# A change to a kernel

A Trainium2 kernel in raw Bass. Each change is traced through the code before it is run; then its result is given, and at the end why.

## The inputs

From the reference program:

~~~python
kernel_name = 'mk_gnn_preln_d1_gnn_r32_d316df'
_drawn_inputs = setup_inputs
def setup_inputs(seed: int=0):
    np.random.seed(seed)
    _w = jnp.asarray
    def _rec_inputs():
        import jax
        import jax.numpy as jnp
        _gk = jax.random.key(seed)
        x = -0.0009044 + 1 * jax.random.normal(jax.random.fold_in(_gk, 1), (3125, 16), jnp.float32)
        src = jax.random.randint(jax.random.fold_in(_gk, 2), (100000,), 0, 3125, jnp.int32)
        dst = jnp.minimum((3125 * jax.random.uniform(jax.random.fold_in(_gk, 3), (100000,)) ** 2.0).astype(jnp.int32), 99999)
        _o = jnp.argsort(dst, stable=True)
        src = src[_o]
        dst = dst[_o]
        edge_attr_8 = 0.000398945 + 1.00003 * jax.random.normal(jax.random.fold_in(_gk, 11), (100000, 8), jnp.float32)
        return (x, src, dst, edge_attr_8)
    x, src, dst, edge_attr_8 = _rec_inputs()
    def _L0_gnn_setup():
        import jax, jax.numpy as jnp
        import numpy as np
        N_NODES = 3125
        N_EDGES = 25000
        IN_C = 16
        OUT_C = 16
        EDGE_DIM = 8
        HIDDEN = 64
        def _layernorm(h, w, b, eps=1e-05):
            mu = jnp.mean(h, axis=-1, keepdims=True)
            var = jnp.mean(jnp.square(h - mu), axis=-1, keepdims=True)
            return (h - mu) * jax.lax.rsqrt(var + eps) * w + b
        key = jax.random.key(seed)
        ks = jax.random.split(key, 12)
        x = jax.random.normal(ks[0], (N_NODES, IN_C), dtype=jnp.float32)
        edge_index = jax.random.randint(ks[1], (2, N_EDGES), 0, N_NODES, dtype=jnp.int64)
        edge_attr = jax.random.normal(ks[2], (N_EDGES, EDGE_DIM), dtype=jnp.float32)
        s1 = 1.0 / np.sqrt(EDGE_DIM)
        s2 = 1.0 / np.sqrt(HIDDEN)
        s3 = 1.0 / np.sqrt(IN_C)
        W1 = jax.random.uniform(ks[3], (EDGE_DIM, HIDDEN), jnp.float32, -s1, s1)
        b1 = jax.random.uniform(ks[4], (HIDDEN,), jnp.float32, -s1, s1)
        W2 = jax.random.uniform(ks[5], (HIDDEN, OUT_C * IN_C), jnp.float32, -s2, s2)
        b2 = jax.random.uniform(ks[6], (OUT_C * IN_C,), jnp.float32, -s2, s2)
        root = jax.random.uniform(ks[7], (IN_C, OUT_C), jnp.float32, -s3, s3)
        bias = jnp.zeros((OUT_C,), jnp.float32)
        ln_w = jnp.ones((OUT_C,), jnp.float32)
        ln_b = jnp.zeros((OUT_C,), jnp.float32)
        return {'x': x, 'edge_index': edge_index, 'edge_attr': edge_attr, 'W1': W1, 'b1': b1, 'W2': W2, 'b2': b2, 'root': root, 'bias': bias, 'ln_w': ln_w, 'ln_b': ln_b}
    _L0_gnn_all = _L0_gnn_setup()
    _L0_gnn_in = {k: v for k, v in _L0_gnn_all.items() if k in ('W1', 'b1', 'W2', 'b2', 'root', 'bias', 'ln_w', 'ln_b')}
    del _L0_gnn_all
    return {'x': x, 'src': src, 'dst': dst, 'edge_attr_8': edge_attr_8, 'L0_gnn_W1': _L0_gnn_in['W1'], 'L0_gnn_b1': _L0_gnn_in['b1'], 'L0_gnn_W2': _L0_gnn_in['W2'], 'L0_gnn_b2': _L0_gnn_in['b2'], 'L0_gnn_root': _L0_gnn_in['root'], 'L0_gnn_bias': _L0_gnn_in['bias'], 'L0_gnn_ln_w': _L0_gnn_in['ln_w'], 'L0_gnn_ln_b': _L0_gnn_in['ln_b']}
def setup_inputs(seed=0):
    import zlib
    import numpy as np
    out = dict(_drawn_inputs(seed))
    spreads = {'L0_gnn_bias': (0.0, 0.1), 'L0_gnn_ln_w': (1.0, 0.2), 'L0_gnn_ln_b': (0.0, 0.1)}
    factors = {}
    for name, (base, spread) in spreads.items():
        noise = np.random.default_rng([zlib.crc32(name.encode()), seed]).standard_normal(out[name].shape)
        drawn = base * np.exp(spread * noise) if base else spread * noise
        out[name] = jnp.asarray(drawn.astype(out[name].dtype))
    for name, factor in factors.items():
        out[name] = (out[name] * factor).astype(out[name].dtype)
    return out
~~~

## The kernel

This version passes the check below.

~~~python
import concourse.bass as bass
from concourse import mybir
from contextlib import ExitStack
P = 128
N_NODES = 3125
N_EDGES = 100000
C = 16
ED = 8
HID = 64
HALVES = P // HID
TILES = 4
GE = TILES * P
HE = GE // HALVES
NG = -(-N_EDGES // GE)
WINS = -(-N_NODES // P)
SUMS = WINS * P
PAD_DST = SUMS
PICKS = (1, 1, 1, 1, 1, 1, 1, 2)
PAIR = 2
BUFS = 8
PAIRS = BUFS // PAIR
CYCLE = len(PICKS) // PAIR
AHEAD = 3
SPAN = 40
MC = 2 * C + 1
BANK = 512
LOW = 256
CHUNKS = LOW // P
HIGHS = -(-N_NODES // LOW)
SCALE = 2.0 ** 13
FLOOR = -8.0
EPS = 1e-5
def gnn_layer(nc, x, edge_t, edge_nodes, pick_src, dst_rows, w1_rows, w2_rows, root_rows, close_rows, rows,
              x_table, span_table, out):
    fp32, i32, fp16, u8 = mybir.dt.float32, mybir.dt.int32, mybir.dt.float16, mybir.dt.uint8
    ALU, ACT, AX = mybir.AluOpType, mybir.ActivationFunctionType, mybir.AxisListType
    PAIRS_ALL = NG // PAIR
    FULL = N_NODES // P
    REST = N_NODES - FULL * P
    KC = P // C
    CH = -(-WINS // KC)
    EROWS = HALVES * ED + 1
    AC = C + 1
    with ExitStack() as ctx:
        def sb(name, shape, dt=fp32):
            return ctx.enter_context(nc.sbuf_tensor(name, shape, dt))
        def ps(name, shape):
            return ctx.enter_context(nc.psum_tensor(name, shape, fp32))
        def sem(name):
            return ctx.enter_context(nc.semaphore(name))
        def fetched(b):
            return TILES - PICKS[b % len(PICKS)]
        def picks_before(b):
            return sum(PICKS[i % len(PICKS)] for i in range(b - b % PAIR, b))
        def pair_picks(q):
            return sum(PICKS[i % len(PICKS)] for i in range(q * PAIR, (q + 1) * PAIR))
        x_in = sb("x_in", [P, WINS, C])
        xh = sb("xh", [P, WINS, C])
        xh_b = sb("xh_b", [P, WINS, C])
        sq = sb("sq", [P, WINS, C])
        cen = sb("cen", [P, WINS, C])
        root_part = sb("root_part", [P, WINS, C])
        stat = sb("stat", [P, 3, WINS])
        one = sb("one", [P, 1])
        eps = sb("eps", [P, 1])
        warm = sb("warm", [P, 1])
        row_params = sb("row_params", [P, 3, C])
        ident = sb("ident", [P, P])
        root_diag = sb("root_diag", [P, P])
        close = sb("close", [MC, AC])
        xT = sb("xT", [P, CH, P])
        node_i = sb("node_i", [P, SUMS], i32)
        dst_sb = sb("dst_sb", [PAIRS_ALL, 2, GE], i32)
        span_f = sb("span_f", [PAIRS_ALL, 2, 2], i32)
        span_w = sb("span_w", [PAIRS_ALL, 2, PAIR], i32)
        spans = sb("spans", [1, NG * 2], i32)
        w1_diag = sb("w1_diag", [P, P])
        w2_diag = sb("w2_diag", [P, HALVES * C * C])
        xh_scaled = sb("xh_scaled", [P, WINS, C])
        pick_hi = sb("pick_hi", [P, CHUNKS, C, HIGHS], fp16)
        pick_lo = sb("pick_lo", [P, CHUNKS, C, HIGHS], fp16)
        lower_f = sb("lower_f", [HIGHS, C, HIGHS])
        lower = sb("lower", [HIGHS, C, HIGHS], fp16)
        minus_i = sb("minus_i", [P, CHUNKS], i32)
        minus = sb("minus", [P, CHUNKS])
        tiny = sb("tiny", [P, 1])
        ea = [sb(f"ea{i}", [P, PAIR, HE]) for i in range(PAIRS)]
        nodes = [sb(f"nodes{i}", [P, 2, PAIR, TILES], i32) for i in range(PAIRS)]
        mx = [sb(f"mx{i}", [P, TILES, MC]) for i in range(BUFS)]
        pick_ix = [sb(f"pick_ix{i}", [P, pair_picks(i) * P], i32) for i in range(PAIRS)]
        most = max(pair_picks(q) for q in range(PAIRS)) * P
        low_away = sb("low_away", [P, CHUNKS, most], fp16)
        high_away = sb("high_away", [HIGHS, most], fp16)
        low_hot = [sb(f"low_hot{i}", [P, CHUNKS, pair_picks(i) * P], fp16) for i in range(PAIRS)]
        high_hot = [sb(f"high_hot{i}", [HIGHS, pair_picks(i) * P], fp16) for i in range(PAIRS)]
        hT = [sb(f"hT{i}", [P, HE]) for i in range(2)]
        prod = [sb(f"prod{i}", [P, TILES, C, C]) for i in range(2)]
        onehot = [sb(f"onehot{i}", [P, TILES, SPAN]) for i in range(BUFS)]
        onehot_x = sb("onehot_x", [P, TILES, SPAN])
        acc = sb("acc", [MC, SUMS])
        sums = [ps(f"sums{i}", [P, BANK]) for i in range(2)]
        hps = ps("hps", [P, BANK])
        picked = ps("picked", [P, BANK])
        we = [ps(f"we{i}", [P, TILES, C * C]) for i in range(2)]
        pT = we[0][:, 0:2, :].rearrange("p t c -> p (t c)")
        closed = we[1][:, 0:2, :].rearrange("p t c -> p (t c)")[:, 0:WINS * AC]
        s_x = sem("s_x")
        s_par = sem("s_par")
        s_w = sem("s_w")
        s_dst = sem("s_dst")
        s_one = sem("s_one")
        s_ones = sem("s_ones")
        s_warm = sem("s_warm")
        s_eaz = sem("s_eaz")
        s_iota = sem("s_iota")
        s_id0 = sem("s_id0")
        s_id = sem("s_id")
        s_low = sem("s_low")
        s_byte = sem("s_byte")
        s_minus = sem("s_minus")
        s_diag = sem("s_diag")
        s_close = sem("s_close")
        s_v = sem("s_v")
        s_var = sem("s_var")
        s_sd = sem("s_sd")
        s_xh = sem("s_xh")
        s_table = sem("s_table")
        s_tables = sem("s_tables")
        s_xT = sem("s_xT")
        s_xTc = sem("s_xTc")
        s_root = sem("s_root")
        s_rootc = sem("s_rootc")
        s_spanw = sem("s_spanw")
        s_spand = sem("s_spand")
        s_span = sem("s_span")
        s_ea = [sem(f"s_ea{i}") for i in range(PAIRS)]
        s_nodes = [sem(f"s_nodes{i}") for i in range(PAIRS)]
        s_gath = [sem(f"s_gath{i}") for i in range(BUFS)]
        s_pix = [sem(f"s_pix{i}") for i in range(PAIRS)]
        s_away = sem("s_away")
        s_hots = sem("s_hots")
        s_pick = sem("s_pick")
        s_sel = sem("s_sel")
        s_hps = sem("s_hps")
        s_h = sem("s_h")
        s_we = sem("s_we")
        s_prod = sem("s_prod")
        s_msg = sem("s_msg")
        s_oh = sem("s_oh")
        s_sum = sem("s_sum")
        s_ohx = sem("s_ohx")
        s_sumx = sem("s_sumx")
        s_acc = sem("s_acc")
        s_accx = sem("s_accx")
        s_settled = sem("s_settled")
        s_all = sem("s_all")
        s_closed = sem("s_closed")
        s_pre = sem("s_pre")
        s_act = sem("s_act")
        s_fin = sem("s_fin")
        s_out = sem("s_out")
        block = ctx.enter_context(nc.Block())
        ROUNDS = NG // BUFS
        FURTHER = 1
        def ahead(n, b, early, k, m):
            new = early + m if early is not None and early + m < BUFS else None
            return n + m, (b + m) % BUFS, new, k + (b + m) // BUFS
        def loop_groups(eng, step):
            for n in range(BUFS):
                step(n, n, n, 1)
            with eng.Fori(1, ROUNDS) as it:
                for b in range(BUFS):
                    step(it * BUFS + b, b, None, it + 1)
            for n in range(ROUNDS * BUFS, NG):
                step(n, n % BUFS, None, n // BUFS + 1)
        def groups_left(n):
            return NG - 1 - n if isinstance(n, int) else NG
        def as_node(eng, register):
            return eng.snap(register, min_val=0, max_val=N_NODES - 1)
        def as_count(eng, register):
            return eng.snap(register, min_val=0, max_val=N_NODES // SPAN)
        @block.sync
        def _(sp):
            sp.dma_start(x_in[:, :, :], x.rearrange("(w p) c -> p w c", p=P)).then_inc(s_x, 16)
            def load_nodes(q, early, k):
                m = (k - 1) * PAIRS + q
                if not early:
                    sp.wait_ge(s_prod, (m - PAIRS) * PAIR + 4)
                sp.dma_start(nodes[q][:, :, :, :], edge_nodes[bass.ds(m, 1), :, :, :, :]
                             .rearrange("a p s g t -> (a p) s g t")).then_inc(s_nodes[q], 16)
            def load_features(q, early, k):
                m = (k - 1) * PAIRS + q
                if not early:
                    sp.wait_ge(s_hots, m - PAIRS + 1)
                first = sum(pair_picks(i) for i in range(q - q % CYCLE, q)) * P
                count = pair_picks(q) * P
                sp.dma_start(pick_ix[q][:, :], pick_src[bass.ds((k - 1) * (PAIRS // CYCLE) + q // CYCLE, 1), first:first + count]
                             .to_broadcast([P, count])).then_inc(s_pix[q], 16)
                if not early:
                    sp.wait_ge(s_hps, (m - PAIRS) * PAIR + PAIR)
                sp.dma_start(ea[q][0:EROWS, :, :], edge_t[bass.ds(m, 1), :, :, :]
                             .rearrange("a f g e -> (a f) g e")).then_inc(s_ea[q], 16)
            load_nodes(0, True, 1)
            sp.wait_ge(s_eaz, PAIRS)
            load_features(0, True, 1)
            load_nodes(1, True, 1)
            sp.wait_ge(s_xh, 1)
            sp.dma_start(x_table.rearrange("(w p) c -> p w c", p=P), xh[:, :, :]).then_inc(s_table, 16)
            load_features(1, True, 1)
            sp.wait_ge(s_spanw, 1)
            sp.dma_start(span_table.rearrange("(r k) -> r k", k=4), span_w[:, :, :].rearrange("r a b -> r (a b)")).then_inc(s_spand, 16)
            sp.wait_ge(s_spand, 16)
            sp.dma_start(spans[:, :], span_table.rearrange("(a k) -> a k", a=1)).then_inc(s_span, 16)
            for q in range(2, PAIRS):
                load_nodes(q, True, 1)
                load_features(q, True, 1)
            with sp.Fori(1, ROUNDS) as it:
                for q in range(PAIRS):
                    load_features(q, False, it + 1)
                    load_nodes(q, False, it + 1)
            for m in range(ROUNDS * PAIRS, NG // PAIR):
                load_features(m % PAIRS, False, m // PAIRS + 1)
                load_nodes(m % PAIRS, False, m // PAIRS + 1)
            sp.wait_ge(s_table, 16)
            sp.wait_ge(s_fin, 1)
            sp.dma_start(out[0:FULL * P, :].rearrange("(w p) c -> p w c", p=P), cen[:, 0:FULL, :]).then_inc(s_out, 16)
            sp.dma_start(out[FULL * P:N_NODES, :], cen[0:REST, FULL, :]).then_inc(s_out, 16)
            sp.wait_ge(s_out, 32)
        @block.gpsimd
        def _(pool):
            for q in range(PAIRS):
                nc.gpsimd.memset(ea[q][:, :, :], 0.0).then_inc(s_eaz, 1)
            nc.gpsimd.memset(ident[:, :], 0.0).then_inc(s_id0, 1)
            nc.gpsimd.memset(lower_f[:, :, :], FLOOR).then_inc(s_id0, 1)
            nc.gpsimd.iota(minus_i[:, :], pattern=[[-P, CHUNKS]], base=0, channel_multiplier=-1).then_inc(s_byte, 1)
            pool.wait_ge(s_id0, 2)
            nc.gpsimd.affine_select(out=ident[:, :], in_=ident[:, :], compare_op=ALU.not_equal, fill=1.0,
                                    base=0, pattern=[[-1, P]], channel_multiplier=1).then_inc(s_id, 1)
            nc.gpsimd.affine_select(out=lower_f[:, :, :], in_=lower_f[:, :, :], compare_op=ALU.not_equal, fill=0.0,
                                    base=0, pattern=[[0, C], [-1, HIGHS]], channel_multiplier=1).then_inc(s_low, 1)
            nc.gpsimd.iota(node_i[:, :], pattern=[[1, SUMS]], base=0, channel_multiplier=0).then_inc(s_iota, 1)
            added = pool.alloc_register("groups_added")
            pool.reg_mov(added, 5)
            pool.wait_ge(s_table, 16)
            def gather(n, b, early, k):
                q, g = b // PAIR, b % PAIR
                if early is None and not isinstance(n, int):
                    so_far = pool.snap(pool.snap(added, min_val=1, max_val=NG) - g)
                    if g == 0:
                        filled = pool.snap(16 * k)
                        pool.wait_ge(s_nodes[q], filled)
                    pool.wait_ge(s_hps, so_far)
                    pool.reg_add(added, added, 1)
                else:
                    if g == 0:
                        pool.wait_ge(s_nodes[q], 16 * k)
                    if early is None:
                        pool.wait_ge(s_hps, n - BUFS + 5 - g)
                for t in range(fetched(b)):
                    pool.indirect_dma_start(
                        out=mx[b][:, t, C + 1:MC], out_offset=None, in_=x_table,
                        in_offset=bass.IndirectOffsetOnAxis(ap=nodes[q][:, 0, g, t:t + 1], axis=0)).then_inc(s_gath[b], 16)
            loop_groups(pool, gather)
        @block.scalar
        def _(act):
            act.dma_start(dst_sb[:, :, :], dst_rows.rearrange("(r h) e -> r h e", h=2)).then_inc(s_dst, 16)
            act.wait_ge(s_one, 3)
            nc.scalar.activation(warm[:, 0:1], one[:, :], ACT.Sqrt).then_inc(s_warm, 1)
            act.wait_ge(s_var, 1)
            nc.scalar.activation(stat[:, 1, :], stat[:, 0, :], ACT.Sqrt, scale=1.0 / C, bias=eps[:, :]).then_inc(s_sd, 1)
            act.dma_start(w1_diag[:, :], w1_rows).then_inc(s_w, 16)
            act.dma_start(w2_diag[:, :], w2_rows).then_inc(s_w, 16)
            act.dma_start(root_diag[:, :], root_rows).then_inc(s_diag, 16)
            act.dma_start(row_params[:, :, :], rows).then_inc(s_par, 16)
            act.dma_start(close[:, :], close_rows).then_inc(s_close, 16)
            act.wait_ge(s_warm, 1)
            nc.scalar.activation(warm[:, 0:1], one[:, :], ACT.Silu).then_inc(s_warm, 1)
            act.wait_ge(s_minus, 1)
            def pick_hots(n, b, early, k):
                q = b // PAIR
                act.wait_ge(s_pix[q], 16 * k)
                if early is None or early >= PAIR:
                    act.wait_ge(s_hots, (k - 1) * PAIRS + q)
                byte = pick_ix[q][:, :].bitcast(u8).rearrange("p (e k) -> p k e", k=4)
                count = pair_picks(q) * P
                for c in range(CHUNKS):
                    nc.scalar.activation(low_away[:, c, 0:count], byte[:, 0, :], ACT.Abs, bias=minus[:, c:c + 1])
                nc.scalar.activation(high_away[:, 0:count], byte[0:HIGHS, 1, :], ACT.Abs, bias=minus[0:HIGHS, 0:1]).then_inc(s_away, 1)
                if early is None:
                    act.wait_ge(s_pick, n - BUFS + PAIR)
                act.wait_ge(s_away, (k - 1) * PAIRS + (q + 1))
                nc.scalar.activation(low_hot[q][:, :, :], low_away[:, :, 0:count], ACT.Relu, bias=tiny[:, :], scale=-1.0 / SCALE)
                nc.scalar.activation(high_hot[q][:, :], high_away[:, 0:count], ACT.Relu, bias=one[0:HIGHS, :],
                                     scale=-1.0).then_inc(s_hots, 1)
            def hidden(n, b, early, k):
                act.wait_ge(s_hps, n + 1)
                if early is None or early >= 2:
                    act.wait_ge(s_we, n - 1)
                nc.scalar.activation(hT[b % 2][:, :], hps[:, 0:HE], ACT.Silu).then_inc(s_h, 1)
            def step(n, b, early, k):
                if groups_left(n) >= 1:
                    hidden(*ahead(n, b, early, k, 1))
                if (b + AHEAD) % PAIR == 0 and groups_left(n) >= AHEAD:
                    pick_hots(*ahead(n, b, early, k, AHEAD))
            pick_hots(0, 0, 0, 1)
            hidden(0, 0, 0, 1)
            pick_hots(PAIR, PAIR, PAIR, 1)
            loop_groups(act, step)
            act.wait_ge(s_warm, 2)
            nc.scalar.activation(warm[:, 0:1], one[:, :], ACT.Sqrt).then_inc(s_warm, 1)
            act.wait_ge(s_var, 2)
            nc.scalar.activation(stat[:, 1, :], stat[:, 0, :], ACT.Sqrt, scale=1.0 / C, bias=eps[:, :]).then_inc(s_sd, 1)
            act.wait_ge(s_warm, 3)
            nc.scalar.activation(warm[:, 0:1], one[:, :], ACT.Silu).then_inc(s_warm, 1)
            act.wait_ge(s_pre, 1)
            nc.scalar.activation(sq[:, :, :], cen[:, :, :], ACT.Silu).then_inc(s_act, 1)
        @block.tensor
        def _(pe):
            pe.wait_ge(s_xh, 1)
            pe.wait_ge(s_id, 1)
            flat = xh[:, :, :].rearrange("p w c -> p (w c)")
            for k in range(CH):
                cols = min(P, WINS * C - k * P)
                nc.tensor.transpose(pT[0:cols, k * P:(k + 1) * P], flat[:, k * P:k * P + cols],
                                    ident[:, :]).then_inc(s_xT, 1)
            pe.wait_ge(s_xTc, 1)
            pe.wait_ge(s_diag, 16)
            for k in range(CH):
                cols = min(P, WINS * C - k * P)
                nc.tensor.matmul(pT[:, k * P:k * P + cols], xT[0:cols, k, :], root_diag[0:cols, 0:cols],
                                 start=True, stop=True).then_inc(s_root, 1)
            def hidden(n, b, early, k):
                if b % PAIR == 0:
                    pe.wait_ge(s_ea[b // PAIR], 16 * k)
                if early is None or early >= 1:
                    pe.wait_ge(s_h, n)
                nc.tensor.matmul(hps[:, 0:HE], w1_diag[:, :], ea[b // PAIR][:, b % PAIR, :], start=True, stop=True).then_inc(s_hps, 1)
            def edge_matrices(n, b, early, k):
                pe.wait_ge(s_h, n + 1)
                if early is None or early >= 2:
                    pe.wait_ge(s_prod, n - 1)
                for j in range(TILES // HALVES):
                    last = nc.tensor.matmul(we[b % 2][:, HALVES * j:HALVES * (j + 1), :], hT[b % 2][:, j * P:(j + 1) * P],
                                            w2_diag[:, :], start=True, stop=True)
                last.then_inc(s_we, 1)
            def pick(n, b, early, k):
                q = b // PAIR
                if b % PAIR == 0:
                    pe.wait_ge(s_hots, (k - 1) * PAIRS + (q + 1))
                if early is None or early >= 1:
                    pe.wait_ge(s_sel, n)
                for i in range(TILES - fetched(b)):
                    at = (picks_before(b) + i) * P
                    to = picked[:, i * C * HIGHS:(i + 1) * C * HIGHS]
                    for c in range(CHUNKS):
                        for part in (pick_hi, pick_lo):
                            nc.tensor.matmul(to, low_hot[q][:, c, at:at + P], part[:, c, :, :],
                                             start=(c == 0 and part is pick_hi), stop=False)
                    last = nc.tensor.matmul(to, high_hot[q][:, at:at + P], lower[:, :, :], start=False, stop=True)
                last.then_inc(s_pick, 1)
            def sum_span(hot, b, bank=None):
                bank = b % 2 if bank is None else bank
                for t in range(TILES):
                    last = nc.tensor.matmul(sums[bank][0:MC, 0:SPAN], mx[b][:, t, :], hot[:, t, :],
                                            start=(t == 0), stop=(t == TILES - 1))
                return last
            def scatter(n, b):
                pe.wait_ge(s_msg, n + 1)
                sum_span(onehot[b], b).then_inc(s_sum, 1)
            more = [pe.alloc_register(f"more{i}") for i in range(PAIR)]
            def load_pair(n, b, k):
                pe.reg_load(more, spans[0:1, bass.ds(((k - 1) * PAIRS + b // PAIR) * 2 * PAIR + PAIR, PAIR)])
            def scatter_further(b):
                with pe.If(as_count(pe, more[0]) + as_count(pe, more[1])):
                    for i in range(PAIR):
                        with pe.If(as_count(pe, more[i])):
                            with pe.Fori(0, as_count(pe, more[i])):
                                pe.reg_add(done, done, 1)
                                pe.wait_ge(s_ohx, pe.snap(done, min_val=1, max_val=NG * N_NODES))
                                sum_span(onehot_x, (b - PAIR + i) % BUFS, FURTHER).then_inc(s_sumx, 1)
            pe.wait_ge(s_w, 16 * 2)
            done = pe.alloc_register("further_done")
            pe.reg_mov(done, 0)
            hidden(0, 0, 0, 1)
            pe.wait_ge(s_tables, 3)
            pick(0, 0, 0, 1)
            pe.wait_ge(s_rootc, 1)
            edge_matrices(0, 0, 0, 1)
            hidden(1, 1, 1, 1)
            pick(1, 1, 1, 1)
            pe.wait_ge(s_ones, BUFS)
            pe.wait_ge(s_span, 16)
            def step(n, b, early, k):
                left = groups_left(n)
                if left >= 1:
                    edge_matrices(*ahead(n, b, early, k, 1))
                if b % PAIR == 0:
                    if not (isinstance(n, int) and n == 0):
                        scatter_further(b)
                    load_pair(n, b, k)
                if left >= 2:
                    hidden(*ahead(n, b, early, k, 2))
                    pick(*ahead(n, b, early, k, 2))
                scatter(n, b)
            loop_groups(pe, step)
            scatter_further(NG % BUFS)
            pe.wait_ge(s_all, 1)
            pe.wait_ge(s_close, 16)
            for w in range(WINS):
                last = nc.tensor.matmul(closed[:, w * AC:(w + 1) * AC], acc[:, w * P:(w + 1) * P], close[:, :],
                                        start=True, stop=True)
            last.then_inc(s_closed, 1)
        @block.vector
        def _(dve):
            chain = [0]
            def link(ins):
                chain[0] += 1
                ins.then_inc(s_v, 1)
                dve.wait_ge(s_v, chain[0])
            def wide(ap, k=C):
                return ap.rearrange("p (w a) -> p w a", a=1).to_broadcast([P, WINS, k])
            def param(k):
                return row_params[:, k:k + 1, :].to_broadcast([P, WINS, C])
            def norm(dst, src, nth):
                link(nc.vector.tensor_reduce(stat[:, 0, :], src, axis=AX.X, op=ALU.add))
                link(nc.vector.scalar_tensor_tensor(dst, wide(stat[:, 0, :]), -1.0 / C, src, ALU.mult, ALU.add))
                link(nc.vector.tensor_tensor(sq[:, :, :], dst, dst, ALU.mult))
                nc.vector.tensor_reduce(stat[:, 0, :], sq[:, :, :], axis=AX.X, op=ALU.add).then_inc(s_var, 1)
                dve.wait_ge(s_sd, nth)
                link(nc.vector.reciprocal(stat[:, 2, :], stat[:, 1, :]))
            nc.vector.memset(one[:, :], 1.0).then_inc(s_one, 1)
            nc.vector.memset(eps[:, :], EPS).then_inc(s_one, 1)
            nc.vector.memset(tiny[:, :], 1.0 / SCALE).then_inc(s_one, 1)
            for b in range(BUFS):
                nc.vector.memset(mx[b][:, :, C:C + 1], 1.0).then_inc(s_ones, 1)
            dve.wait_ge(s_x, 16)
            norm(cen[:, :, :], x_in[:, :, :], 1)
            nc.vector.scalar_tensor_tensor(xh[:, :, :], cen[:, :, :], 0.0, wide(stat[:, 2, :]),
                                           ALU.max, ALU.mult).then_inc(s_xh, 1)
            dve.wait_ge(s_dst, 16)
            nc.vector.tensor_reduce(span_f[:, :, 0], dst_sb[:, :, :], axis=AX.X, op=ALU.min)
            link(nc.vector.tensor_reduce(span_f[:, :, 1], dst_sb[:, :, :], axis=AX.X, op=ALU.max))
            nc.vector.tensor_copy(span_w[:, 0, :], span_f[:, :, 0])
            link(nc.vector.scalar_tensor_tensor(span_f[:, :, 1], span_f[:, :, 1], float(N_NODES - 1), span_f[:, :, 0],
                                                ALU.min, ALU.subtract))
            link(nc.vector.tensor_scalar(span_f[:, :, 1], span_f[:, :, 1], 3, None, ALU.arith_shift_right))
            link(nc.vector.tensor_scalar(span_f[:, :, 1], span_f[:, :, 1], 205.0, None, ALU.mult))
            nc.vector.tensor_scalar(span_w[:, 1, :], span_f[:, :, 1], 10, None, ALU.arith_shift_right).then_inc(s_spanw, 1)
            dve.wait_ge(s_byte, 1)
            nc.vector.tensor_copy(minus[:, :], minus_i[:, :]).then_inc(s_minus, 1)
            dve.wait_ge(s_xh, 1)
            link(nc.vector.tensor_scalar(xh_scaled[:, :, :], xh[:, :, :], SCALE, None, ALU.mult))
            nc.vector.memset(pick_hi[:, :, :, :], 0.0)
            link(nc.vector.memset(pick_lo[:, :, :, :], 0.0))
            for c in range(CHUNKS):
                n_high = len(range(c, WINS, CHUNKS))
                of = xh_scaled[:, c:WINS:CHUNKS, :].rearrange("p w c -> p c w")
                link(nc.vector.tensor_copy(pick_hi[:, c, :, 0:n_high], of))
                nc.vector.tensor_tensor(pick_lo[:, c, :, 0:n_high], of, pick_hi[:, c, :, 0:n_high],
                                        ALU.subtract).then_inc(s_tables, 1)
            dve.wait_ge(s_low, 1)
            nc.vector.tensor_copy(lower[:, :, :], lower_f[:, :, :]).then_inc(s_tables, 1)
            full = (WINS * C) // P
            rest = WINS * C - full * P
            dve.wait_ge(s_xT, CH)
            nc.vector.tensor_copy(xT[:, 0:full, :], pT[:, 0:full * P].rearrange("p (k n) -> p k n", n=P))
            nc.vector.tensor_copy(xT[0:rest, full, :], pT[0:rest, full * P:(full + 1) * P]).then_inc(s_xTc, 1)
            dve.wait_ge(s_root, CH)
            dve.wait_ge(s_par, 16)
            nc.vector.tensor_tensor(root_part[:, :, :], pT[:, 0:WINS * C].rearrange("p (w c) -> p w c", c=C), param(0),
                                    ALU.add).then_inc(s_rootc, 1)
            nc.vector.memset(acc[:, :], 0.0).then_inc(s_acc, 1)
            link(nc.vector.tensor_tensor(xh_b[:, :, :], xh[:, :, :], param(2), ALU.add))
            def select(n, b, early, k):
                dve.wait_ge(s_pick, n + 1)
                count = TILES - fetched(b)
                nc.vector.tensor_reduce(mx[b][:, fetched(b):TILES, C + 1:MC],
                                        picked[:, 0:count * C * HIGHS].rearrange("p (t c h) -> p t c h", c=C, h=HIGHS),
                                        axis=AX.X, op=ALU.max).then_inc(s_sel, 1)
            def span_hots(hot, b, node):
                span = node_i[:, bass.ds(node, SPAN)].rearrange("p (a j) -> p a j", a=1).to_broadcast([P, TILES, SPAN])
                dst = nodes[b // PAIR][:, 1, b % PAIR, :].rearrange("p (t a) -> p t a", a=1).to_broadcast([P, TILES, SPAN])
                return nc.vector.tensor_tensor(hot[:, :, :], span, dst, ALU.is_equal)
            node = [dve.alloc_register(f"node{i}") for i in range(BUFS)]
            more = [dve.alloc_register(f"more{i}") for i in range(BUFS)]
            start = dve.alloc_register("span_start")
            further = dve.alloc_register("further_done")
            dve.reg_mov(further, 0)
            def load_pair(n, b, early, k):
                dve.reg_load(node[b:b + PAIR] + more[b:b + PAIR],
                             spans[0:1, bass.ds(((k - 1) * PAIRS + b // PAIR) * 2 * PAIR, 2 * PAIR)])
            def one_hots(n, b, early, k):
                if b % PAIR == 0:
                    dve.wait_ge(s_nodes[b // PAIR], 16 * k)
                if early is None:
                    dve.wait_ge(s_sum, n - BUFS + 1)
                span_hots(onehot[b], b, as_node(dve, node[b])).then_inc(s_oh, 1)
            def fold(bank, at):
                return nc.vector.tensor_tensor(acc[:, bass.ds(at, SPAN)], sums[bank][0:MC, 0:SPAN],
                                               acc[:, bass.ds(at, SPAN)], ALU.add)
            def fold_first(n, b):
                dve.wait_ge(s_acc, n + 1)
                dve.wait_ge(s_sum, n + 1)
                fold(b % 2, as_node(dve, node[b])).then_inc(s_acc, 1)
            def fold_further(n, b):
                before = (b - 1) % BUFS
                with dve.If(as_count(dve, more[before]) + as_count(dve, more[b])):
                    for i in (before, b):
                        with dve.If(as_count(dve, more[i])):
                            dve.reg_mov(start, node[i])
                            with dve.Fori(0, as_count(dve, more[i])):
                                dve.reg_add(start, start, SPAN)
                                span_hots(onehot_x, i, as_node(dve, start)).then_inc(s_ohx, 1)
                                dve.reg_add(further, further, 1)
                                count = dve.snap(further, min_val=1, max_val=NG * N_NODES)
                                folded = dve.snap(n + 2)
                                dve.wait_ge(s_sumx, count)
                                dve.wait_ge(s_acc, folded)
                                fold(FURTHER, as_node(dve, start)).then_inc(s_accx, 1)
                                dve.wait_ge(s_accx, count)
                                dve.sem_inc(s_settled, 1)
            dve.wait_ge(s_iota, 1)
            dve.wait_ge(s_span, 16)
            load_pair(0, 0, 0, 1)
            one_hots(0, 0, 0, 1)
            select(0, 0, 0, 1)
            def step(n, b, early, k):
                left = groups_left(n)
                dve.wait_ge(s_gath[b], 16 * fetched(b) * k)
                dve.wait_ge(s_sel, n + 1)
                dve.wait_ge(s_we, n + 1)
                xs = mx[b][:, :, C + 1:MC].rearrange("p t (a c) -> p t a c", a=1).to_broadcast([P, TILES, C, C])
                nc.vector.tensor_tensor(prod[b % 2][:, :, :, :], we[b % 2][:, :, :].rearrange("p t (o i) -> p t o i", i=C),
                                        xs, ALU.mult).then_inc(s_prod, 1)
                if left >= 1:
                    select(*ahead(n, b, early, k, 1))
                    one_hots(*ahead(n, b, early, k, 1))
                if not (isinstance(n, int) and n == 0):
                    fold_first(n - 1, (b - 1) % BUFS)
                dve.wait_ge(s_prod, n + 1)
                nc.vector.tensor_reduce(mx[b][:, :, 0:C], prod[b % 2][:, :, :, :], axis=AX.X, op=ALU.add).then_inc(s_msg, 1)
                if b % PAIR == 0:
                    if left >= PAIR:
                        load_pair(*ahead(n, b, early, k, PAIR))
                    if not (isinstance(n, int) and n == 0):
                        fold_further(n - 1, (b - 1) % BUFS)
            loop_groups(dve, step)
            fold_first(NG - 1, (NG - 1) % BUFS)
            fold_further(NG - 1, (NG - 1) % BUFS)
            dve.drain().then_inc(s_all, 1)
            dve.wait_ge(s_closed, 1)
            by_node = closed.rearrange("p (w c) -> p w c", c=AC)
            link(nc.vector.tensor_scalar(stat[:, 0, :], by_node[:, :, C], 1.0, None, ALU.max))
            link(nc.vector.reciprocal(stat[:, 2, :], stat[:, 0, :]))
            link(nc.vector.tensor_tensor(cen[:, :, :], by_node[:, :, 0:C], wide(stat[:, 2, :]), ALU.mult))
            link(nc.vector.tensor_tensor(root_part[:, :, :], cen[:, :, :], root_part[:, :, :], ALU.add))
            norm(cen[:, :, :], root_part[:, :, :], 2)
            link(nc.vector.tensor_tensor(cen[:, :, :], cen[:, :, :], wide(stat[:, 2, :]), ALU.mult))
            link(nc.vector.tensor_tensor(cen[:, :, :], cen[:, :, :], param(1), ALU.mult))
            nc.vector.tensor_tensor(cen[:, :, :], cen[:, :, :], xh_b[:, :, :], ALU.add).then_inc(s_pre, 1)
            dve.wait_ge(s_act, 1)
            nc.vector.tensor_tensor(cen[:, :, :], sq[:, :, :], x_in[:, :, :], ALU.add).then_inc(s_fin, 1)
def kernel(x, src, dst, edge_attr_8, L0_gnn_W1, L0_gnn_b1, L0_gnn_W2, L0_gnn_b2, L0_gnn_root, L0_gnn_bias,
           L0_gnn_ln_w, L0_gnn_ln_b):
    import numpy as np
    import concourse.bacc as bacc
    from concourse.bass_utils import run_bass_kernel_spmd as run
    pad = NG * GE - N_EDGES
    src_p = np.pad(np.asarray(src), (0, pad)).reshape(NG, TILES, P)
    dst_p = np.pad(np.asarray(dst), (0, pad), constant_values=PAD_DST).reshape(NG, TILES, P)
    ea_p = np.pad(np.asarray(edge_attr_8), ((0, pad), (0, 0))).reshape(NG // PAIR, PAIR, TILES // HALVES, HALVES, P, ED)
    w1, b1 = np.asarray(L0_gnn_W1), np.asarray(L0_gnn_b1)
    w2 = np.asarray(L0_gnn_W2).reshape(HID, C, C).transpose(0, 2, 1).reshape(HID, C * C)
    w1_rows = np.zeros((P, P), w1.dtype)
    w2_rows = np.zeros((P, HALVES * C * C), w2.dtype)
    for h in range(HALVES):
        w1_rows[h * ED:(h + 1) * ED, h * HID:(h + 1) * HID] = w1
        w1_rows[HALVES * ED, h * HID:(h + 1) * HID] = b1
        w2_rows[h * HID:(h + 1) * HID, h * C * C:(h + 1) * C * C] = w2
    root_rows = np.zeros((P, P), np.asarray(L0_gnn_root).dtype)
    for d in range(0, P, C):
        root_rows[d:d + C, d:d + C] = np.asarray(L0_gnn_root)
    close_rows = np.eye(MC, C + 1, dtype=np.asarray(L0_gnn_b2).dtype)
    close_rows[C + 1:, 0:C] = np.asarray(L0_gnn_b2).reshape(C, C)
    edge_t = np.empty((NG // PAIR, HALVES * ED + 1, PAIR, HE), ea_p.dtype)
    edge_t[:, :-1] = ea_p.transpose(0, 3, 5, 1, 2, 4).reshape(NG // PAIR, HALVES * ED, PAIR, HE)
    edge_t[:, -1] = 1
    all_src = np.pad(src_p, ((0, -NG % len(PICKS)), (0, 0), (0, 0))).reshape(-1, len(PICKS), TILES, P)
    arrays = {
        "x": np.pad(np.asarray(x), ((0, WINS * P - N_NODES), (0, 0))),
        "edge_t": edge_t,
        "edge_nodes": np.stack([src_p, dst_p]).reshape(2, NG // PAIR, PAIR, TILES, P).transpose(1, 4, 0, 2, 3),
        "pick_src": np.concatenate([all_src[:, i, TILES - p:].reshape(-1, p * P)
                                    for i, p in enumerate(PICKS)], axis=1),
        "dst_rows": dst_p.reshape(NG, GE),
        "w1_rows": w1_rows,
        "w2_rows": w2_rows,
        "root_rows": root_rows,
        "close_rows": close_rows,
        "rows": np.broadcast_to(np.stack([np.asarray(L0_gnn_bias), np.asarray(L0_gnn_ln_w), np.asarray(L0_gnn_ln_b)]),
                                (P, 3, C)),
    }
    arrays = {k: np.ascontiguousarray(v) for k, v in arrays.items()}
    nc = bacc.Bacc("TRN2", target_bir_lowering=False, num_devices=1)
    aps = {k: nc.dram_tensor(k, v.shape, mybir.dt.from_np(v.dtype), kind="ExternalInput").ap() for k, v in arrays.items()}
    x_table = nc.dram_tensor("x_table", (WINS * P, C), mybir.dt.float32, kind="Internal").ap()
    span_table = nc.dram_tensor("span_table", (NG * 2,), mybir.dt.int32, kind="Internal").ap()
    out = nc.dram_tensor("out", (N_NODES, C), mybir.dt.float32, kind="ExternalOutput").ap()
    gnn_layer(nc, x_table=x_table, span_table=span_table, out=out, **aps)
    return run(nc, [arrays], core_ids=[0]).results[0]["out"]
~~~

## The check

Each version is built for the chip and then run in the instruction-level simulator with its race detector on. The run must end, and the outputs must be finite and agree with the reference within bounds. A version can fail by a data race, a semaphore race, a deadlock, NaN or inf, wrong values, a read of memory that it has not written, or a refusal by the build. The simulator fills memory that was never written with NaN and refuses most reads of bytes that still belong to an earlier tile.

## Change 1, to the kernel above

~~~diff
--- before.py
+++ after.py
@@ -41,6 +41,7 @@
     CH = -(-WINS // KC)
     EROWS = HALVES * ED + 1
     AC = C + 1
+    PARTS = (slice(0, 14), slice(14, WINS))
     with ExitStack() as ctx:
         def sb(name, shape, dt=fp32):
             return ctx.enter_context(nc.sbuf_tensor(name, shape, dt))
@@ -102,8 +103,9 @@
         hps = ps("hps", [P, BANK])
         picked = ps("picked", [P, BANK])
         we = [ps(f"we{i}", [P, TILES, C * C]) for i in range(2)]
-        pT = we[0][:, 0:2, :].rearrange("p t c -> p (t c)")
-        closed = we[1][:, 0:2, :].rearrange("p t c -> p (t c)")[:, 0:WINS * AC]
+        pT = we[1][:, 0:2, :].rearrange("p t c -> p (t c)")
+        closed = [we[0][:, 2 * i:2 * i + 2, :].rearrange("p t c -> p (t c)")[:, 0:(part.stop - part.start) * AC]
+                  .rearrange("p (w c) -> p w c", c=AC) for i, part in enumerate(PARTS)]
         s_x = sem("s_x")
         s_par = sem("s_par")
         s_w = sem("s_w")
@@ -222,10 +224,13 @@
                 load_features(m % PAIRS, False, m // PAIRS + 1)
                 load_nodes(m % PAIRS, False, m // PAIRS + 1)
             sp.wait_ge(s_table, 16)
-            sp.wait_ge(s_fin, 1)
-            sp.dma_start(out[0:FULL * P, :].rearrange("(w p) c -> p w c", p=P), cen[:, 0:FULL, :]).then_inc(s_out, 16)
+            for i, part in enumerate(PARTS):
+                sp.wait_ge(s_fin, 1 + i)
+                full = min(part.stop, FULL)
+                sp.dma_start(out[part.start * P:full * P, :].rearrange("(w p) c -> p w c", p=P),
+                             cen[:, part.start:full, :]).then_inc(s_out, 16)
             sp.dma_start(out[FULL * P:N_NODES, :], cen[0:REST, FULL, :]).then_inc(s_out, 16)
-            sp.wait_ge(s_out, 32)
+            sp.wait_ge(s_out, 16 * (len(PARTS) + 1))
         @block.gpsimd
         def _(pool):
             for q in range(PAIRS):
@@ -264,18 +269,17 @@
         @block.scalar
         def _(act):
             act.dma_start(dst_sb[:, :, :], dst_rows.rearrange("(r h) e -> r h e", h=2)).then_inc(s_dst, 16)
+            act.dma_start(w1_diag[:, :], w1_rows).then_inc(s_w, 16)
+            act.dma_start(w2_diag[:, :], w2_rows).then_inc(s_w, 16)
             act.wait_ge(s_one, 3)
             nc.scalar.activation(warm[:, 0:1], one[:, :], ACT.Sqrt).then_inc(s_warm, 1)
-            act.wait_ge(s_var, 1)
-            nc.scalar.activation(stat[:, 1, :], stat[:, 0, :], ACT.Sqrt, scale=1.0 / C, bias=eps[:, :]).then_inc(s_sd, 1)
-            act.dma_start(w1_diag[:, :], w1_rows).then_inc(s_w, 16)
-            act.dma_start(w2_diag[:, :], w2_rows).then_inc(s_w, 16)
             act.dma_start(root_diag[:, :], root_rows).then_inc(s_diag, 16)
             act.dma_start(row_params[:, :, :], rows).then_inc(s_par, 16)
             act.dma_start(close[:, :], close_rows).then_inc(s_close, 16)
+            act.wait_ge(s_var, 1)
+            nc.scalar.activation(stat[:, 1, :], stat[:, 0, :], ACT.Sqrt, scale=1.0 / C, bias=eps[:, :]).then_inc(s_sd, 1)
             act.wait_ge(s_warm, 1)
             nc.scalar.activation(warm[:, 0:1], one[:, :], ACT.Silu).then_inc(s_warm, 1)
-            act.wait_ge(s_minus, 1)
             def pick_hots(n, b, early, k):
                 q = b // PAIR
                 act.wait_ge(s_pix[q], 16 * k)
@@ -302,18 +306,21 @@
                     hidden(*ahead(n, b, early, k, 1))
                 if (b + AHEAD) % PAIR == 0 and groups_left(n) >= AHEAD:
                     pick_hots(*ahead(n, b, early, k, AHEAD))
+            hidden(0, 0, 0, 1)
+            act.wait_ge(s_minus, 1)
             pick_hots(0, 0, 0, 1)
-            hidden(0, 0, 0, 1)
             pick_hots(PAIR, PAIR, PAIR, 1)
             loop_groups(act, step)
             act.wait_ge(s_warm, 2)
             nc.scalar.activation(warm[:, 0:1], one[:, :], ACT.Sqrt).then_inc(s_warm, 1)
-            act.wait_ge(s_var, 2)
-            nc.scalar.activation(stat[:, 1, :], stat[:, 0, :], ACT.Sqrt, scale=1.0 / C, bias=eps[:, :]).then_inc(s_sd, 1)
+            for i, part in enumerate(PARTS):
+                act.wait_ge(s_var, 2 + i)
+                nc.scalar.activation(stat[:, 1, part], stat[:, 0, part], ACT.Sqrt, scale=1.0 / C, bias=eps[:, :]).then_inc(s_sd, 1)
             act.wait_ge(s_warm, 3)
             nc.scalar.activation(warm[:, 0:1], one[:, :], ACT.Silu).then_inc(s_warm, 1)
-            act.wait_ge(s_pre, 1)
-            nc.scalar.activation(sq[:, :, :], cen[:, :, :], ACT.Silu).then_inc(s_act, 1)
+            for i, part in enumerate(PARTS):
+                act.wait_ge(s_pre, 1 + i)
+                nc.scalar.activation(sq[:, part, :], cen[:, part, :], ACT.Silu).then_inc(s_act, 1)
         @block.tensor
         def _(pe):
             pe.wait_ge(s_xh, 1)
@@ -323,12 +330,13 @@
                 cols = min(P, WINS * C - k * P)
                 nc.tensor.transpose(pT[0:cols, k * P:(k + 1) * P], flat[:, k * P:k * P + cols],
                                     ident[:, :]).then_inc(s_xT, 1)
-            pe.wait_ge(s_xTc, 1)
-            pe.wait_ge(s_diag, 16)
-            for k in range(CH):
-                cols = min(P, WINS * C - k * P)
-                nc.tensor.matmul(pT[:, k * P:k * P + cols], xT[0:cols, k, :], root_diag[0:cols, 0:cols],
-                                 start=True, stop=True).then_inc(s_root, 1)
+            def root_product():
+                pe.wait_ge(s_xTc, 1)
+                pe.wait_ge(s_diag, 16)
+                for k in range(CH):
+                    cols = min(P, WINS * C - k * P)
+                    nc.tensor.matmul(pT[:, k * P:k * P + cols], xT[0:cols, k, :], root_diag[0:cols, 0:cols],
+                                     start=True, stop=True).then_inc(s_root, 1)
             def hidden(n, b, early, k):
                 if b % PAIR == 0:
                     pe.wait_ge(s_ea[b // PAIR], 16 * k)
@@ -382,12 +390,13 @@
             done = pe.alloc_register("further_done")
             pe.reg_mov(done, 0)
             hidden(0, 0, 0, 1)
+            edge_matrices(0, 0, 0, 1)
+            hidden(1, 1, 1, 1)
             pe.wait_ge(s_tables, 3)
             pick(0, 0, 0, 1)
+            root_product()
+            pick(1, 1, 1, 1)
             pe.wait_ge(s_rootc, 1)
-            edge_matrices(0, 0, 0, 1)
-            hidden(1, 1, 1, 1)
-            pick(1, 1, 1, 1)
             pe.wait_ge(s_ones, BUFS)
             pe.wait_ge(s_span, 16)
             def step(n, b, early, k):
@@ -406,10 +415,11 @@
             scatter_further(NG % BUFS)
             pe.wait_ge(s_all, 1)
             pe.wait_ge(s_close, 16)
-            for w in range(WINS):
-                last = nc.tensor.matmul(closed[:, w * AC:(w + 1) * AC], acc[:, w * P:(w + 1) * P], close[:, :],
-                                        start=True, stop=True)
-            last.then_inc(s_closed, 1)
+            for i, part in enumerate(PARTS):
+                for w in range(part.start, part.stop):
+                    last = nc.tensor.matmul(closed[i][:, w - part.start, :], acc[:, w * P:(w + 1) * P], close[:, :],
+                                            start=True, stop=True)
+                last.then_inc(s_closed, 1)
         @block.vector
         def _(dve):
             chain = [0]
@@ -417,25 +427,30 @@
                 chain[0] += 1
                 ins.then_inc(s_v, 1)
                 dve.wait_ge(s_v, chain[0])
-            def wide(ap, k=C):
-                return ap.rearrange("p (w a) -> p w a", a=1).to_broadcast([P, WINS, k])
-            def param(k):
-                return row_params[:, k:k + 1, :].to_broadcast([P, WINS, C])
-            def norm(dst, src, nth):
-                link(nc.vector.tensor_reduce(stat[:, 0, :], src, axis=AX.X, op=ALU.add))
-                link(nc.vector.scalar_tensor_tensor(dst, wide(stat[:, 0, :]), -1.0 / C, src, ALU.mult, ALU.add))
-                link(nc.vector.tensor_tensor(sq[:, :, :], dst, dst, ALU.mult))
-                nc.vector.tensor_reduce(stat[:, 0, :], sq[:, :, :], axis=AX.X, op=ALU.add).then_inc(s_var, 1)
+            ALL = slice(0, WINS)
+            def wide(row, part):
+                return stat[:, row, part].rearrange("p (w a) -> p w a", a=1).to_broadcast([P, part.stop - part.start, C])
+            def param(k, part):
+                return row_params[:, k:k + 1, :].to_broadcast([P, part.stop - part.start, C])
+            def norm(dst, src, part):
+                link(nc.vector.tensor_reduce(stat[:, 0, part], src[:, part, :], axis=AX.X, op=ALU.add))
+                link(nc.vector.scalar_tensor_tensor(dst[:, part, :], wide(0, part), -1.0 / C, src[:, part, :], ALU.mult, ALU.add))
+                link(nc.vector.tensor_tensor(sq[:, part, :], dst[:, part, :], dst[:, part, :], ALU.mult))
+                nc.vector.tensor_reduce(stat[:, 0, part], sq[:, part, :], axis=AX.X, op=ALU.add).then_inc(s_var, 1)
+            def inverse(part, nth):
                 dve.wait_ge(s_sd, nth)
-                link(nc.vector.reciprocal(stat[:, 2, :], stat[:, 1, :]))
+                link(nc.vector.reciprocal(stat[:, 2, part], stat[:, 1, part]))
             nc.vector.memset(one[:, :], 1.0).then_inc(s_one, 1)
             nc.vector.memset(eps[:, :], EPS).then_inc(s_one, 1)
             nc.vector.memset(tiny[:, :], 1.0 / SCALE).then_inc(s_one, 1)
             for b in range(BUFS):
                 nc.vector.memset(mx[b][:, :, C:C + 1], 1.0).then_inc(s_ones, 1)
+            half = SUMS // 2
+            nc.vector.memset(acc[:, 0:half], 0.0).then_inc(s_acc, 1)
             dve.wait_ge(s_x, 16)
-            norm(cen[:, :, :], x_in[:, :, :], 1)
-            nc.vector.scalar_tensor_tensor(xh[:, :, :], cen[:, :, :], 0.0, wide(stat[:, 2, :]),
+            norm(cen, x_in, ALL)
+            inverse(ALL, 1)
+            nc.vector.scalar_tensor_tensor(xh[:, :, :], cen[:, :, :], 0.0, wide(2, ALL),
                                            ALU.max, ALU.mult).then_inc(s_xh, 1)
             dve.wait_ge(s_dst, 16)
             nc.vector.tensor_reduce(span_f[:, :, 0], dst_sb[:, :, :], axis=AX.X, op=ALU.min)
@@ -465,12 +480,7 @@
             dve.wait_ge(s_xT, CH)
             nc.vector.tensor_copy(xT[:, 0:full, :], pT[:, 0:full * P].rearrange("p (k n) -> p k n", n=P))
             nc.vector.tensor_copy(xT[0:rest, full, :], pT[0:rest, full * P:(full + 1) * P]).then_inc(s_xTc, 1)
-            dve.wait_ge(s_root, CH)
-            dve.wait_ge(s_par, 16)
-            nc.vector.tensor_tensor(root_part[:, :, :], pT[:, 0:WINS * C].rearrange("p (w c) -> p w c", c=C), param(0),
-                                    ALU.add).then_inc(s_rootc, 1)
-            nc.vector.memset(acc[:, :], 0.0).then_inc(s_acc, 1)
-            link(nc.vector.tensor_tensor(xh_b[:, :, :], xh[:, :, :], param(2), ALU.add))
+            nc.vector.memset(acc[:, half:SUMS], 0.0).then_inc(s_acc, 1)
             def select(n, b, early, k):
                 dve.wait_ge(s_pick, n + 1)
                 count = TILES - fetched(b)
@@ -499,7 +509,7 @@
                 return nc.vector.tensor_tensor(acc[:, bass.ds(at, SPAN)], sums[bank][0:MC, 0:SPAN],
                                                acc[:, bass.ds(at, SPAN)], ALU.add)
             def fold_first(n, b):
-                dve.wait_ge(s_acc, n + 1)
+                dve.wait_ge(s_acc, n + 2)
                 dve.wait_ge(s_sum, n + 1)
                 fold(b % 2, as_node(dve, node[b])).then_inc(s_acc, 1)
             def fold_further(n, b):
@@ -513,7 +523,7 @@
                                 span_hots(onehot_x, i, as_node(dve, start)).then_inc(s_ohx, 1)
                                 dve.reg_add(further, further, 1)
                                 count = dve.snap(further, min_val=1, max_val=NG * N_NODES)
-                                folded = dve.snap(n + 2)
+                                folded = dve.snap(n + 3)
                                 dve.wait_ge(s_sumx, count)
                                 dve.wait_ge(s_acc, folded)
                                 fold(FURTHER, as_node(dve, start)).then_inc(s_accx, 1)
@@ -524,6 +534,11 @@
             load_pair(0, 0, 0, 1)
             one_hots(0, 0, 0, 1)
             select(0, 0, 0, 1)
+            dve.wait_ge(s_root, CH)
+            dve.wait_ge(s_par, 16)
+            nc.vector.tensor_tensor(root_part[:, :, :], pT[:, 0:WINS * C].rearrange("p (w c) -> p w c", c=C), param(0, ALL),
+                                    ALU.add).then_inc(s_rootc, 1)
+            link(nc.vector.tensor_tensor(xh_b[:, :, :], xh[:, :, :], param(2, ALL), ALU.add))
             def step(n, b, early, k):
                 left = groups_left(n)
                 dve.wait_ge(s_gath[b], 16 * fetched(b) * k)
@@ -548,18 +563,21 @@
             fold_first(NG - 1, (NG - 1) % BUFS)
             fold_further(NG - 1, (NG - 1) % BUFS)
             dve.drain().then_inc(s_all, 1)
-            dve.wait_ge(s_closed, 1)
-            by_node = closed.rearrange("p (w c) -> p w c", c=AC)
-            link(nc.vector.tensor_scalar(stat[:, 0, :], by_node[:, :, C], 1.0, None, ALU.max))
-            link(nc.vector.reciprocal(stat[:, 2, :], stat[:, 0, :]))
-            link(nc.vector.tensor_tensor(cen[:, :, :], by_node[:, :, 0:C], wide(stat[:, 2, :]), ALU.mult))
-            link(nc.vector.tensor_tensor(root_part[:, :, :], cen[:, :, :], root_part[:, :, :], ALU.add))
-            norm(cen[:, :, :], root_part[:, :, :], 2)
-            link(nc.vector.tensor_tensor(cen[:, :, :], cen[:, :, :], wide(stat[:, 2, :]), ALU.mult))
-            link(nc.vector.tensor_tensor(cen[:, :, :], cen[:, :, :], param(1), ALU.mult))
-            nc.vector.tensor_tensor(cen[:, :, :], cen[:, :, :], xh_b[:, :, :], ALU.add).then_inc(s_pre, 1)
-            dve.wait_ge(s_act, 1)
-            nc.vector.tensor_tensor(cen[:, :, :], sq[:, :, :], x_in[:, :, :], ALU.add).then_inc(s_fin, 1)
+            for i, part in enumerate(PARTS):
+                dve.wait_ge(s_closed, 1 + i)
+                link(nc.vector.tensor_scalar(stat[:, 0, part], closed[i][:, :, C], 1.0, None, ALU.max))
+                link(nc.vector.reciprocal(stat[:, 2, part], stat[:, 0, part]))
+                link(nc.vector.tensor_tensor(cen[:, part, :], closed[i][:, :, 0:C], wide(2, part), ALU.mult))
+                link(nc.vector.tensor_tensor(root_part[:, part, :], cen[:, part, :], root_part[:, part, :], ALU.add))
+                norm(cen, root_part, part)
+            for i, part in enumerate(PARTS):
+                inverse(part, 2 + i)
+                link(nc.vector.tensor_tensor(cen[:, part, :], cen[:, part, :], wide(2, part), ALU.mult))
+                link(nc.vector.tensor_tensor(cen[:, part, :], cen[:, part, :], param(1, part), ALU.mult))
+                nc.vector.tensor_tensor(cen[:, part, :], cen[:, part, :], xh_b[:, part, :], ALU.add).then_inc(s_pre, 1)
+            for i, part in enumerate(PARTS):
+                dve.wait_ge(s_act, 1 + i)
+                nc.vector.tensor_tensor(cen[:, part, :], sq[:, part, :], x_in[:, part, :], ALU.add).then_inc(s_fin, 1)
 def kernel(x, src, dst, edge_attr_8, L0_gnn_W1, L0_gnn_b1, L0_gnn_W2, L0_gnn_b2, L0_gnn_root, L0_gnn_bias,
            L0_gnn_ln_w, L0_gnn_ln_b):
     import numpy as np
~~~

### Trace

1. The diff in order.
   - `PARTS` splits windows 0..13 and 14..24.
   - `pT` moves to the first bank of `we[1]`. `closed` becomes two views, one in each bank of `we[0]`.
   - SP stores per part on `s_fin` 1 and 2, then waits `s_out` 48.
   - ACT issues the weight DMAs earlier, runs `hidden(0)` before `pick_hots(0)`, and splits the closing Sqrt and Silu by part.
   - PE wraps the root product in `root_product()`, reorders the prologue and increments `s_closed` twice.
   - DVE gives `wide`, `param` and `norm` a part and adds `inverse`. It splits the `acc` memset, raises the `s_acc` thresholds, moves `root_part` and `xh_b` after `select(0)`, and splits the tail.

2. Sizes. WINS = 25, SUMS = 3200, NG = 196, CH = 4, FULL = 24, REST = 53. Each `we[i]` is 4 × 256 fp32 = 4 KiB, two banks; the four one-bank tensors before them bring the total to eight. `pT` is 512 fp32, exactly one bank. `closed[0]` uses 14 × 17 = 238 columns and `closed[1]` 11 × 17 = 187, each inside its own bank. Every matmul into them writes 17 columns from `acc` [33,128] and `close` [33,17], so shapes agree.

3. Can the new prologue deadlock? PE passes `s_xh`, `s_id`, does four transposes (`s_xT` = 4), then waits `s_w` 32. Both `s_w` DMAs are issued before any dependent ACT wait. `hidden(0)` waits `s_ea[0]` 16; SP issues it after `s_eaz` 4. ACT must get through `s_var` 1 first: DVE's first norm increments it after `s_x` and needs nothing from PE. ACT then runs `hidden(0)` on `s_hps` 1, giving `s_h` 1.

4. PE `edge_matrices(0)` needs `s_h` 1 and raises `s_we` to 1; `hidden(1)` needs `s_h` 1 and raises `s_hps` to 2. `pe.wait_ge(s_tables, 3)` is met by DVE before its `s_xT` wait. `pick(0)` needs `s_hots` 1: ACT waits `s_minus` 1, which DVE issues after `s_byte`, then `s_pix[0]` 16. No link points back to PE's later code.

5. Next on PE is `root_product()`, with `s_xTc` 1 from DVE's copies and `s_diag` 16. Then `pick(1)` waits `s_sel` 1. DVE reaches `select(0)` after `s_iota`, `s_span` and `s_nodes[0]`; `s_pick` 1 has come from `pick(0)`. DVE then waits `s_root` 4, whose matmuls stand before `pick(1)` on PE. The question of a cycle between `s_root` and `s_sel` closes there. `s_span` hangs on SP, whose waits up to it are `s_eaz`, `s_xh`, `s_spanw` and `s_spand`, none from this region. PE's `s_rootc` 1 comes from DVE after `s_root` and `s_par`.

6. Does `pT` collide with group work? `edge_matrices(0)` now runs while DVE may be copying `pT` to `xT`. It writes `we[0]` banks, and `pT` is in `we[1]`. The root product overwrites `pT` only after `s_xTc`. `edge_matrices(1)` writes `we[1]` in step 0, after `pe.wait_ge(s_rootc, 1)`, so DVE's read is finished. During that read PE may run `pick(1)`, which writes `picked`, another bank. Root matmuls each carry `start=True, stop=True` on disjoint columns; as the Trainium skill's page on PSUM states, a first matmul clears bits rather than data over the bank, so earlier products stay.

7. `hps` and `hT`. `hidden(1)` overwrites `hps` after `s_h` 1, which marks ACT's read complete. ACT's `hidden(1)` runs in step 0 after `pick_hots(PAIR)`; that call waits `s_pix[1]` and `s_hots` 1, already due. `hT[0]` is rewritten by `hidden(2)` after `s_we` 1. `minus` is read only in `pick_hots`, still behind `s_minus`. The steady loops of PE and Pool are untouched, so gather's `s_hps` threshold for n = 8, 5, still lies behind `scatter(0)` and the further scatters of groups 0 and 1.

8. `s_acc` by hand. The memsets of columns 0..1599 and 1600..3199 give 2. `fold_first(0)` waits 2, leaves 3. `fold_first(1)` waits 3, leaves 4. A middle `fold_first(99)` waits 101, which fold 98 leaves; the last, 195, waits 197 and leaves 198. `fold_further(n)` waits n + 3: after fold 1 that is 4, the value just reached. No other wait uses `s_acc`. Both halves are zeroed before any fold.

9. Moved DVE work. `root_part` uses `row_params` behind `s_par`. `root_part` is read again only at the tail, after PE waited `s_rootc` and produced the later `s_we`, so it is ordered. `xh_b` is linked. `xT` bytes: three full blocks plus `xT[0:16, 3, :]`, and the fourth matmul reads 16 rows.

10. Tail, PE against DVE. PE waits `s_all`, incremented by a DVE drain after all folds, so every DVE read of `we[0]` and write of `acc` is done. After window 13, `s_closed` is 1; the TensorE page of the Trainium skill gives in-order matmul completion. DVE reads `closed[0]` in bank 0 of `we[0]` while PE writes bank 1: is that a collision? The banks differ, so no. `closed[1]` is read after `s_closed` 2. Each DVE instruction has one PSUM input.

11. Tail, DVE against ACT. `norm` raises `s_var` to 2 for part 0 and 3 for part 1. ACT reads `stat[:, 0, 0:14]` and writes `stat[:, 1, 0:14]` while DVE handles columns 14..24 of rows 0 and 2: disjoint. `inverse(part, 2 + i)` waits `s_sd` 2 and 3; the first Sqrt had given 1. Within a part, up to `s_pre`, each dependent DVE operation follows a `link`, and the unlinked reduce feeds ACT, whose `s_sd` is awaited. The `s_v` chain still counts each `link` call once, since the loops unroll in Python.

12. ACT writes `sq` part 0 after `s_pre` 1; DVE's reads of `sq` finished before `s_var` 3, already awaited. DVE overwrites `cen` part 0 after `s_act` 1, when ACT has read it. The DMA of `cen[:, 0:14]` follows `s_fin` 1, while DVE writes `cen[:, 14:25]`. The second DMA covers windows 14..23, rows 1792..3071, and the last one 53 rows of window 24 after `s_fin` 2. Three increments of 16 make 48. `out` is covered exactly.

13. Names: `wide`, `param` and `norm` have no caller left with old arguments; `cen`, `x_in` and `root_part` are passed as tensors and sliced inside. `full` in SP and in DVE are separate locals. No allocation grows.

14. No fault follows from the lines. The riskiest new access is the root product in `we[1]` beside early group work, closed by `pe.wait_ge(s_rootc, 1)`; the second is the split `closed`, closed by one bank per part and `dve.wait_ge(s_closed, 1 + i)`. The forecast is a pass.

Verdict before the run: it passes the check (chance of passing: 91 in 100).

### Result

The version passed the check.

## Why change 1 passed

A near version failed with a data race:

~~~text
PsumBankConflict: PSUM bank conflict (core 0): DVE READ(we0) and the earlier PE WRITE(we0) both use PSUM bank 4, partitions 0-31, and nothing orders them: the earlier instruction is PE instruction #2503 and engine DVE is only synchronized with PE instructions through #2494.
Prior Instruction I-1756 :  PE Matmult out=[dt.float32@we0_set+374:[[1024, 128], [1, 17]]] in=[dt.float32@close_set:[[17, 33], [1, 17]], dt.float32@acc_set+2816:[[3200, 33], [1, 128]]] start_tensor_calc=True stop_tensor_calc=True tile_size=(64, 128) tile_position=(0, 0) 
[cut]
~~~

From that version to this one:

~~~diff
--- before.py
+++ after.py
@@ -105,5 +105,6 @@
         we = [ps(f"we{i}", [P, TILES, C * C]) for i in range(2)]
         pT = we[1][:, 0:2, :].rearrange("p t c -> p (t c)")
-        closed = we[0][:, 0:2, :].rearrange("p t c -> p (t c)")[:, 0:WINS * AC]
+        closed = [we[0][:, 2 * i:2 * i + 2, :].rearrange("p t c -> p (t c)")[:, 0:(part.stop - part.start) * AC]
+                  .rearrange("p (w c) -> p w c", c=AC) for i, part in enumerate(PARTS)]
         s_x = sem("s_x")
         s_par = sem("s_par")
@@ -415,7 +416,7 @@
             pe.wait_ge(s_all, 1)
             pe.wait_ge(s_close, 16)
-            for part in PARTS:
+            for i, part in enumerate(PARTS):
                 for w in range(part.start, part.stop):
-                    last = nc.tensor.matmul(closed[:, w * AC:(w + 1) * AC], acc[:, w * P:(w + 1) * P], close[:, :],
+                    last = nc.tensor.matmul(closed[i][:, w - part.start, :], acc[:, w * P:(w + 1) * P], close[:, :],
                                             start=True, stop=True)
                 last.then_inc(s_closed, 1)
@@ -563,10 +564,9 @@
             fold_further(NG - 1, (NG - 1) % BUFS)
             dve.drain().then_inc(s_all, 1)
-            by_node = closed.rearrange("p (w c) -> p w c", c=AC)
             for i, part in enumerate(PARTS):
                 dve.wait_ge(s_closed, 1 + i)
-                link(nc.vector.tensor_scalar(stat[:, 0, part], by_node[:, part, C], 1.0, None, ALU.max))
+                link(nc.vector.tensor_scalar(stat[:, 0, part], closed[i][:, :, C], 1.0, None, ALU.max))
                 link(nc.vector.reciprocal(stat[:, 2, part], stat[:, 0, part]))
-                link(nc.vector.tensor_tensor(cen[:, part, :], by_node[:, part, 0:C], wide(2, part), ALU.mult))
+                link(nc.vector.tensor_tensor(cen[:, part, :], closed[i][:, :, 0:C], wide(2, part), ALU.mult))
                 link(nc.vector.tensor_tensor(root_part[:, part, :], cen[:, part, :], root_part[:, part, :], ALU.add))
                 norm(cen, root_part, part)
~~~

The easiest break was the overlap that the split tail creates. DVE starts on part 0 after `dve.wait_ge(s_closed, 1 + i)` with value 1, while PE is still multiplying windows 14 to 24. What keeps this safe is `we[0][:, 2 * i:2 * i + 2, :]` in `closed`: each part covers 2 × 256 fp32, one 2 KiB bank, so DVE reads the first bank while PE writes the second.

The near version kept all 25 windows in `we[0][:, 0:2, :]`. Its message names a PE write at `we0_set+374` with `acc_set+2816`: 374 = 22 × 17 and 2816 = 22 × 128, so window 22, in the second part. DVE was synchronized through #2494. The write is #2503, nine later, which puts #2494 at window 13, the last of part 0 and carrier of the first `s_closed` increment.

DVE's read is likely one of the part 0 reads of `by_node`; the message names no instruction for it. Its columns end at 238, below 374, so the bytes do not overlap. The deciding rule is in the message and in the Trainium skill's page on PSUM: two engines must not use one bank and quadrant at once, whatever the addresses. That page says the chip raises an error rather than arbitrating; the near version on a chip is not run.

The trace in hindsight. The forecast was right. Step 10 decided it: it asked whether DVE's read of part 0 meets PE's writes of part 1, and closed this with separate banks, the exact point on which the near version failed. Step 2 supplied the sizes: 14 × 17 = 238 and 11 × 17 = 187 columns, each within 512.



The recount agrees: folds start at `s_acc` 2, and the last waits 197 and leaves 198; `s_out` ends at 48; the second store covers rows 1792 to 3071. The result also settles, for the simulator, the moved root product in `we[1]` (steps 5 and 6) and the per-part sharing of `stat`, `sq` and `cen` (steps 11 and 12).

To carry over. When a PSUM result is split so that one engine reads the first part while TensorE still writes the next, check that the parts lie in different banks or quadrants; disjoint columns with one semaphore count per part are not enough.
